# A change to a kernel

A Trainium2 kernel in raw Bass. Each change is traced through the code before it is run; then its result is given, and at the end why.

## The inputs

From the reference program:

~~~python
kernel_name = 'mk_macaron_d2_jaxref_r8_3252b5'
~~~

The reference program's inputs, by name, type and shape:

~~~text
L0_attn_x: float32 [16, 256, 128]
L0_attn_w_qkv: float32 [384, 128]
L0_attn_w_gated: float32 [128, 128]
L0_attn_w_proj: float32 [128, 128]
L0_attn_gn_weight: float32 [128]
L0_attn_gn_bias: float32 [128]
L0_ffn_rW1: float32 [128, 512]
L0_ffn_rb1: float32 [512]
L0_ffn_rW2: float32 [512, 512]
L0_ffn_rb2: float32 [512]
L0_ffn_rW3: float32 [512, 8]
L0_ffn_rb3: float32 [8]
L0_ffn_eW1: float32 [8, 128, 512]
L0_ffn_eb1: float32 [8, 512]
L0_ffn_eW2: float32 [8, 512, 128]
L0_ffn_eb2: float32 [8, 128]
L1_attn_w_qkv: float32 [384, 128]
L1_attn_w_proj: float32 [128, 128]
L1_attn_b_proj: float32 [128]
L1_ffn_wq: float32 [128, 128]
L1_ffn_wk: float32 [128, 128]
L1_ffn_wv: float32 [128, 128]
L1_ffn_wp: float32 [128, 128]
L1_ffn_wo: float32 [128, 128]
L1_ffn_ln1_g: float32 [128]
L1_ffn_ln1_b: float32 [128]
L1_ffn_ln2_g: float32 [128]
L1_ffn_ln2_b: float32 [128]
L1_ffn_sel_w: float32 [128, 32]
L1_ffn_keys: float32 [32, 128, 128]
L1_ffn_values: float32 [32, 128, 128]
~~~

## The kernel

This version passes the check below. Parts that the changes do not touch are left out, as marked.

~~~python
from contextlib import ExitStack
import numpy as np
import concourse.bass as bass
from concourse import mybir
F32 = mybir.dt.float32
F32R = mybir.dt.float32r
BF16 = mybir.dt.bfloat16
U32 = mybir.dt.uint32
I32 = mybir.dt.int32
ALU = mybir.AluOpType
ACT = mybir.ActivationFunctionType
AX = mybir.AxisListType
P = 128
B, T, C = 16, 256, 128
TT = T // P
H, HD = 16, 8
QUAD = 4
E0, HID, CAP = 8, 512, 40
KH = HID // P
E1, TOPK = 32, 4
SORTS, FILL = 2, 8
SHARE = B * T // SORTS
TILES = SHARE * TOPK // P + E1
# ... lines 24 to 30 stand in the diff
ROWS = 96
KROWS = ROWS + 3 * H // 2
QSLOT = (0, 0, 0, 1, 1, 2)
KSLOT = (0, 1, 2, 0, 1, 0)
RUNS = ((0, 3), (3, 2), (5, 1))
class Ring:
    def __init__(self, psum, filled, emptied, per, banks):
        self.psum, self.filled, self.emptied, self.per, self.banks = psum, filled, emptied, per, banks
    def nth(self, item, k):
        return item[0] * self.per + k + 1
    def bank(self, item, k):
        return self.psum[:, (item[1] * self.per + k) % self.banks, :]
    def done(self, item, k):
        return self.nth(item, k) + self.banks
class Pool_:
    def __init__(self, nc, ctx, tag):
        self.nc, self.ctx, self.tag, self.sems = nc, ctx, tag, []
        ctx.callback(self.clear)
    def clear(self):
        if self.sems:
            self.nc.clear_and_free_semaphores(self.sems)
            self.nc.all_engine_barrier()
    def sb(self, name, shape, dt=F32):
        return self.ctx.enter_context(self.nc.sbuf_tensor(f"{self.tag}_{name}", shape, dt))
    def ps(self, name, shape, dt=F32):
        return self.ctx.enter_context(self.nc.psum_tensor(f"{self.tag}_{name}", shape, dt))
    def sem(self, name):
        self.sems.append(self.nc.alloc_semaphore(f"{self.tag}_{name}"))
        return self.sems[-1]
def is_first(s, at=0):
    return isinstance(s, int) and s == at
def within(s, first, last):
    return not isinstance(s, int) or first <= s <= last
def before(item, n=1):
    return (item[0] - n, (item[1] + n) % 2)
def after(item):
    return (item[0] + 1, (item[1] + 1) % 2)
def routed_ffn(nc, tag, x_sb, k, w):
    G, GT, NB = B // 2, 4, 4
    S = E0 * CAP
    CHUNKS = [(first, min(P, S - first)) for first in range(0, S, P)]
    NW, WHOLE, LEFT = len(CHUNKS), S // P, S % P
    XW = NB * CAP
    W = GT * P
    HR, KR = 4, 3
    x_g = x_sb[:, :, :].rearrange("p (g t) c -> p g t c", t=GT)
    with ExitStack() as ctx:
        a = Pool_(nc, ctx, tag)
        xn = a.sb("xn", [P, 2, GT, C])
        stats, mv = a.sb("stats", [P, GT, 6]), a.sb("mv", [P, GT, 2])
        veps, rstd = a.sb("veps", [P, GT]), a.sb("rstd", [P, GT])
        xt = a.sb("xt", [P, W])
        xt_hi, xt_lo = a.sb("xt_hi", [P, W], F32R), a.sb("xt_lo", [P, W], F32R)
        h1 = a.sb("h1", [P, KH, W])
        h1_hi, h1_lo = a.sb("h1_hi", [P, KH, W], F32R), a.sb("h1_lo", [P, KH, W], F32R)
        h2 = a.sb("h2", [P, KH, W])
        lp = a.sb("lp", [P, W])
        lg, ex, sc = [a.sb(n, [P, GT, E0]) for n in ("lg", "ex", "sc")]
        top, den = a.sb("top", [P, GT]), a.sb("den", [P, GT])
        best, left = a.sb("best", [P, GT, 8]), a.sb("left", [P, GT, E0])
        mask = a.sb("mask", [P, GT, E0], BF16)
        off, pos = a.sb("off", [P, GT, E0]), a.sb("pos", [P, GT, E0])
# ... lines 93 to 164 left out
        def _(pe):
# ... lines 166 to 276 left out
            def turn_weights(g):
                pe.wait_ge(g_ready, g + 1)
                for t in range(GT):
                    EXPERT[t % 2].free(pe, "weights", (g, t))
                    whole = d[:, t * E0:(t + 1) * E0, :].rearrange("p e s -> p (e s)")
                    for v, (first, rows) in enumerate(CHUNKS):
                        mm = nc.tensor.transpose(EXPERT[t % 2].bank("weights", (g, t))[0:rows, v * P:(v + 1) * P],
                                                 whole[:, first:first + rows], k.ident)
                    mm.then_inc(EXPERT[t % 2].filled, 1)
            def turn_slots(q):
                ea.done(pe, "out", (q, 2))
                ev.done(pe, "out", (q, 3))
                for b in range(NB):
                    EXPERT[b % 2].free(pe, "eos", (q, b))
                    whole = eot[:, b, :, :].rearrange("p e s -> p (e s)")
                    for v, (first, rows) in enumerate(CHUNKS):
                        mm = nc.tensor.transpose(EXPERT[b % 2].bank("eos", (q, b))[0:rows, v * P:(v + 1) * P],
                                                 whole[:, first:first + rows], k.ident)
# ... lines 295 to 512 left out
        def _(dve):
# ... lines 514 to 564 left out
            def pick(g):
# ... lines 566 to 574 left out
                for t in range(GT):
                    last = nc.vector.match_replace(left[:, t, :], best[:, t, :], sc[:, t, :], -1.0)
                last.then_inc(best_step, 1)
            def mark(g):
                dve.wait_ge(best_step, g * 3 + 3)
                nc.vector.tensor_scalar(mask[:, :, :], left[:, :, :], 0.0, None, ALU.is_lt).then_inc(mask_step, 1)
# ... lines 581 to 776 left out
class Desk:
# ... lines 778 to 780 left out
    def _place(self, it, name):
        s = it[0]
        present = [n for n, first, number in self.fills if within(s, first, first + number - 1)]
        n = sum(1 for u in range(s) for _, first, number in self.fills if within(u, first, first + number - 1))
# ... lines 785 to 843 left out
def retention(nc, tag, x_sb, k, io):
# ... lines 845 to 847 left out
    with ExitStack() as ctx:
# ... lines 849 to 868 left out
        y_ps = a.ps("y", [P, 2, 512])
# ... lines 870 to 910 left out
        def _(pe):
# ... lines 912 to 932 left out
            def values(i, r):
# ... lines 934 to 940 left out
                for j in range(QUAD):
                    q = slice(j * QUAD * HD, (j + 1) * QUAD * HD)
                    nc.tensor.matmul(y_ps[q, i % 2, 0:T], vm[:, i % VB, 0, r, q], att[:, n % AR, j, :],
                                     start=(r == 0), stop=False, skip_group_check=True)
                for j in range(QUAD):
                    q = slice(j * QUAD * HD, (j + 1) * QUAD * HD)
                    mm = nc.tensor.matmul(y_ps[q, i % 2, P:T], vm[:, i % VB, 1, r, q], att1[:, n % AR, j, :],
# ... lines 948 to 1024 left out
        def _(act):
# ... lines 1026 to 1033 left out
            def small(s, n):
# ... lines 1035 to 1049 left out
                if i is not None:
# ... lines 1051 to 1053 left out
                    nc.scalar.activation(yn[:, :], y_ps[:, i % 2, 0:T], ACT.Identity, bias=nb[:, 0:1], scale=ga[:, 0:1])\
# ... lines 1055 to 1102 left out
        def _(dve):
# ... lines 1104 to 1121 left out
            def small(s, n):
# ... lines 1123 to 1141 left out
                if i is not None:
                    dve.wait_ge(av_done, (i + 1) * QUAD)
                    nc.vector.bn_stats(ystats[:, :], y_ps[:, i % 2, 0:T]).then_inc(y_stats, 1)
# ... lines 1145 to 1245 left out
def positions_weights(nc, a, io, w):
# ... lines 1247 to 1252 left out
    def load(sp):
# ... lines 1254 to 1261 left out
        for first, run in RUNS:
            for u in range(2):
                sp.dma_start(w.ws[first * HD:(first + run) * HD, u, :, :].rearrange("s h f -> s (h f)"),
# ... lines 1265 to 1279 left out
def relative_ffn(nc, tag, x_sb, k, w, io, ahead=None, then=None, out=None):
    with ExitStack() as ctx:
        opening = Opening(nc, Pool_(nc, ctx, f"{tag}o"), k, w, io) if out is None else \
            Opening(nc, Pool_(nc, ctx, f"{tag}o"), k, w, io, 1, SENT)
# ... lines 1284 to 1293 left out
class Forerun:
    COUNT = 2
    QK, REST = (14, 27), (17, 29)
    def __init__(self, nc, a, tag, x_sb, k, io, room):
# ... lines 1298 to 1301 left out
        words = room[:, :, :].rearrange("p t c -> p (t c)")
# ... lines 1303 to 1417 left out
def plain_attention(nc, tag, x_sb, k, io, begun, lead, room, w):
# ... lines 1419 to 1421 left out
    HALF = H // 2
# ... lines 1423 to 1425 left out
    with ExitStack() as ctx:
# ... lines 1427 to 1435 left out
        vm = room[:, 1, :, :].rearrange("p (v t r) c -> p v t r c", v=VB, t=TT)
# ... lines 1437 to 1440 left out
        pts = (a.sb("pts", [P, TT, QUAD, T]),
               room[:, 0, 0:2 * TT * QUAD, :].rearrange("p e c -> p (e c)").rearrange("p (t j q) -> p t j q", t=TT, j=QUAD))
# ... lines 1443 to 1445 left out
        y_ps = a.ps("y", [P, 512])
# ... lines 1447 to 1465 left out
        back = room[:, 0, E1 - RB * TOPK:E1, :].rearrange("p (n k) c -> p n k c", k=TOPK)
# ... lines 1467 to 1474 left out
        def at(s, n, slot, first=0):
            i = batch(s, slot // NS) if n == slot % NS else None
            return i if i is not None and i >= first else None
# ... lines 1478 to 1526 left out
        def _(pe):
# ... lines 1528 to 1557 left out
            def values(i, r):
# ... lines 1559 to 1566 left out
                for t in range(TT):
                    for j in range(QUAD):
                        q = slice(j * QUAD * HD, (j + 1) * QUAD * HD)
                        mm = nc.tensor.matmul(y_ps[q, r // 2 * T:(r // 2 + 1) * T], vm[:, i % VB, t, r, q], pts[r % 2][:, t, j, :],
# ... lines 1571 to 1666 left out
        def _(act):
# ... lines 1668 to 1688 left out
            def small(s, n):
# ... lines 1690 to 1703 left out
                if i is not None:
# ... lines 1705 to 1707 left out
                    copy(y_sb[:, :, :].rearrange("p h t -> p (h t)"), y_ps[:, :]).then_inc(y_copied, 1)
# ... lines 1709 to 1855 left out
        def _(pool):
# ... lines 1857 to 1867 left out
            def split_maxima(i, half):
# ... lines 1869 to 1873 left out
                first, second, third = (mf[:, half, :, n * HALF:(n + 1) * HALF] for n in range(3))
# ... lines 1875 to 1878 left out
                nc.gpsimd.tensor_tensor(first, whole, r1[:, :, :], ALU.subtract).then_inc(split, 1)
# ... lines 1880 to 1935 left out
            def clear_values():
# ... lines 1937 to 1939 left out
                for first in (16, 2 * C):
                    nc.gpsimd.memset(bass.AP(whole.tensor, whole.offset + first, [list(whole.ap[0]), [QUAD * C, VB * TT], [C + 1, 2],
# ... lines 1942 to 2025 left out
    def normal_tokens(self, act, i):
        act.wait_ge(self.ln_shift, i + 1)
        for t in range(TT):
            self.nc.scalar.activation(self.src[:, i, t, :], self.x_b[:, i, t, :], ACT.Identity, scale=self.rstd[:, 0, t:t + 1],
                                      bias=self.nb[:, 0, t:t + 1]).then_inc(self.src_ready, 1)
    def normal_twice(self, act, i):
        act.wait_ge(self.ln_shift, i + 1)
        for t in range(TT):
            self.nc.scalar.activation(self.xn[:, t, :], self.x_b[:, i, t, :], ACT.Identity, scale=self.rstd[:, 1, t:t + 1],
                                      bias=self.nb[:, 1, t:t + 1]).then_inc(self.xn_ready, 1)
    def turn_tokens(self, pe, i, bank):
        for t in range(TT):
            mm = self.nc.tensor.transpose(bank[:, t * P:(t + 1) * P], self.xn[:, t, :], self.k.ident)
        return mm
    def project_heads(self, pe, i, bank):
        if i == 0:
            pe.wait_ge(self.loaded, self.loads)
            pe.wait_ge(self.wq_scaled, 1)
        for u in range(2):
            mm = self.nc.tensor.matmul(bank[:, u * T:(u + 1) * T], self.wq[:, u, :], self.xt[:, :], start=True, stop=True)
        return mm
    def project_values(self, pe, i, bank):
        for t in range(TT):
            mm = self.nc.tensor.matmul(bank[:, t * P:(t + 1) * P], self.xt[:, t * P:(t + 1) * P], self.wq[:, 2, :], start=True,
                                       stop=True)
        return mm
    def take_tokens(self, act, i, bank):
        if i == 0:
            act.wait_ge(self.w.small_loaded, self.w.small_count)
        return self.nc.scalar.activation(self.xt[:, :], bank[:, 0:T], ACT.Identity, scale=self.w.ln[:, 0:1], bias=self.w.ln[:, 1:2])
    def take_heads(self, act, i, bank):
        if i:
            act.wait_ge(self.rest1, i)
        if i >= 2:
            act.wait_ge(self.bounced, (i - 1) * BOUNCED)
        self.nc.scalar.activation(self.qk[:, :, :].rearrange("p u t -> p (u t)"), bank, ACT.Copy)
        return self.nc.scalar.activation(self.parts[:, i % 2, 0, :, :], bank.rearrange("p (u t) -> p u t", u=2), ACT.Copy)
    def take_values(self, act, i, bank):
        if i == 0:
            act.wait_ge(self.vm_zero, 1)
        for t in range(TT):
            last = self.nc.scalar.activation(heads_of((self.vm, i % 2, t)),
                                             bank[:, t * P:(t + 1) * P].rearrange("p (j r d) -> p r j d", r=QUAD, d=HD), ACT.Copy)
        return last
    def rest_of_heads(self, eng, i):
        eng.tensor_tensor(self.rest[:, :, :], self.qk[:, :, :], self.parts[:, i % 2, 0, :, :], ALU.subtract)\
            .then_inc(self.rest1, 1)
    def second_part(self, act, i):
        act.wait_ge(self.rest1, i + 1)
        self.nc.scalar.activation(self.parts[:, i % 2, 1, :, :], self.rest[:, :, :], ACT.Copy).then_inc(self.part2, 1)
    def third_part(self, eng, i):
        eng.wait_ge(self.part2, i + 1)
        eng.tensor_tensor(self.parts[:, i % 2, 2, :, :], self.rest[:, :, :], self.parts[:, i % 2, 1, :, :],
                                     ALU.subtract).then_inc(self.parts_ready, 1)
class Opening:
    X2B = 4
    STEPS = 7
    DISPATCHED = 16 * TT * TOPK
    def __init__(self, nc, a, k, w, io, sorts=SORTS, number=B):
        self.nc, self.k, self.w, self.io, self.a = nc, k, w, io, a
        self.batches, self.before = number, number // sorts
        self.share, self.offset = (SHARE, k.offset) if number == B else (WIDE, k.wide)
# ... lines 2088 to 2095 stand in the diff
        self.stats, self.mv = a.sb("stats", [P, TT, 6]), a.sb("mv", [P, TT, 2])
        self.veps, self.rstd = a.sb("veps", [P, TT]), a.sb("rstd", [P, TT])
        self.sel, self.best = a.sb("sel", [P, TT, E1]), a.sb("best", [P, TT, 8])
        self.half, self.row = w.half, w.row
        self.index, self.number = a.sb("index", [P, TT, 8], U32), a.sb("number", [P, TT, TOPK])
        self.one = a.sb("one", [P, TT, TOPK, E1])
        self.mask, self.sums = a.sb("mask", [P, TT, E1], BF16), a.sb("sums", [P, SORTS, E1], BF16)
        self.place, self.at = a.sb("place", [P, TT, E1]), a.sb("at", [P, TT, TOPK])
        self.over, self.count = a.sb("over", [E1, self.share // P]), a.sb("count", [E1, 1])
        self.spread, self.ends = a.sb("spread", [E1, P], BF16), a.sb("ends", [E1, 2 * E1], BF16)
        self.passed, self.width = a.sb("passed", [P, E1]), a.sb("width", [P, E1])
        self.pair, self.table = a.sb("pair", [P, 2]), a.sb("table", [1, SORTS, 2 * P], I32)
        self.spare = a.sb("spare", [P, 2])
        (self.s1_stats, self.s1_aggr, self.s1_veps, self.s1_rstd, self.s1_minus, self.s1_shift, self.x2_ready, self.gate_step,
         self.mask_ready, self.counted, self.sums_ready, self.place_step, self.row_ready, self.table_step, self.table_turn,
         self.table_ready, self.fetched, self.gates_ready) = [a.sem(n) for n in (
             "s1_stats s1_aggr s1_veps s1_rstd s1_minus s1_shift x2_ready gate_step mask_ready counted sums_ready place_step row_ready "
             "table_step table_turn table_ready fetched gates_ready").split()]
        self.sent = [a.sem(f"sent{n}") for n in range(self.X2B)]
    def fetch(self, sp):
        for n, name in enumerate(("keys", "values")):
            sp.dma_start(self.kv[:, n, :, :], self.io[name]).then_inc(self.fetched, 16)
    def root(self, pool, i):
        nc, k = self.nc, self.k
        pool.wait_ge(self.s1_aggr, i + 1)
        if i:
            pool.wait_ge(self.x2_ready, i * TT)
        nc.gpsimd.tensor_tensor(self.veps[:, :], self.mv[:, :, 1], k.eps[:, 0:TT], ALU.add).then_inc(self.s1_veps, 1)
        pool.wait_ge(self.s1_veps, i + 1)
        nc.gpsimd.tensor_tensor(self.rstd[:, :], self.veps[:, :], k.minus_half[:, 0:TT], ALU.pow).then_inc(self.s1_rstd, 1)
        pool.wait_ge(self.s1_rstd, i + 1)
        nc.gpsimd.tensor_tensor(self.veps[:, :], self.mv[:, :, 0], self.rstd[:, :], ALU.mult).then_inc(self.s1_minus, 1)
        pool.wait_ge(self.s1_minus, i + 1)
        nc.gpsimd.tensor_tensor(self.nb[:, :], self.veps[:, :], k.minus_one[:, 0:TT], ALU.mult).then_inc(self.s1_shift, 1)
    def normal(self, act, i):
        act.wait_ge(self.s1_shift, i + 1)
        if i >= self.X2B:
            act.wait_ge(self.sent[i % self.X2B], i // self.X2B * self.DISPATCHED)
        for t in range(TT):
            self.nc.scalar.activation(self.x2[:, i % self.X2B, t, :], self.s1[:, t, :], ACT.Identity, scale=self.rstd[:, t:t + 1],
                                      bias=self.nb[:, t:t + 1]).then_inc(self.x2_ready, 1)
    def turn_tokens(self, pe, i, bank):
        pe.wait_ge(self.x2_ready, i * TT + TT)
        for t in range(TT):
            mm = self.nc.tensor.transpose(bank[:, t * P:(t + 1) * P], self.x2[:, i % self.X2B, t, :], self.k.ident)
        return mm
    def tokens(self, i):
        return self.x2s[:, :] if i < self.batches else self.x2d[:, (i - self.batches) * T:(i - self.batches + 1) * T]
    def take_tokens(self, act, i, bank):
        return self.nc.scalar.activation(self.tokens(i), bank[:, 0:T], ACT.Identity, scale=self.w.ln[:, 2:3], bias=self.w.ln[:, 3:4])
    def select(self, pe, i, bank):
        for t in range(TT):
            mm = self.nc.tensor.matmul(bank[:, t * E1:(t + 1) * E1], self.tokens(i)[:, t * P:(t + 1) * P], self.w.selw[:, :], start=True,
                                       stop=True)
        return mm
    def take_selection(self, act, i, bank):
        if i:
            act.wait_ge(self.gate_step, (i - 1) * self.STEPS + (4 if i - 1 < self.batches else self.STEPS))
        return self.nc.scalar.activation(self.sel[:, :, :].rearrange("p t e -> p (t e)"), bank[:, 0:TT * E1], ACT.Exp, scale=-1.0)
    def gate_sum(self, dve, i):
        self.nc.vector.tensor_scalar(self.sel[:, :, :], self.sel[:, :, :], 1.0, None, ALU.add).then_inc(self.gate_step, 1)
    def gate_inverse(self, dve, i):
        dve.wait_ge(self.gate_step, i * self.STEPS + 1)
        self.nc.vector.reciprocal(self.sel[:, :, :], self.sel[:, :, :]).then_inc(self.gate_step, 1)
    def gate_best(self, dve, i):
        dve.wait_ge(self.gate_step, i * self.STEPS + 2)
        self.nc.vector.memset(self.spare[:, 0:1], 0.0)
        for t in range(TT):
            last = self.nc.vector.max(self.best[:, t, :], self.sel[:, t, :])
        last.then_inc(self.gate_step, 1)
    def gate_left(self, dve, i):
        dve.wait_ge(self.gate_step, i * self.STEPS + 3)
        self.nc.vector.memset(self.best[:, :, TOPK:8], -1.0).then_inc(self.gate_step, 1)
        dve.wait_ge(self.gate_step, i * self.STEPS + 4)
        for t in range(TT):
            last = self.nc.vector.match_replace(self.left[:, t, :], self.best[:, t, :], self.sel[:, t, :], 0.0)
        last.then_inc(self.gate_step, 1)
    def gate_kept(self, dve, i):
        dve.wait_ge(self.gate_step, i * self.STEPS + 5)
        half, first = (i - self.batches) // TT, (i - self.batches) % TT * TT
        self.nc.vector.tensor_tensor(self.gates[half][:, first:first + TT, :], self.sel[:, :, :], self.left[:, :, :], ALU.subtract)\
            .then_inc(self.gate_step, 2)
        dve.wait_ge(self.gate_step, (i + 1) * self.STEPS)
        dve.sem_inc(self.gates_ready, 1)
    def gate_index(self, dve, i):
        dve.wait_ge(self.gate_step, i * self.STEPS + 3)
        self.nc.vector.memset(self.spare[:, 1:2], 0.0)
        for t in range(TT):
            last = self.nc.vector.max_index(self.index[:, t, :], self.best[:, t, :], self.sel[:, t, :])
        last.then_inc(self.gate_step, 1)
    def gate_number(self, dve, i):
        dve.wait_ge(self.gate_step, i * self.STEPS + 4)
        self.nc.vector.tensor_scalar(self.half[:, i * TT:(i + 1) * TT, :], self.best[:, :, 0:TOPK], 0.5, None, ALU.mult)
        self.nc.vector.tensor_copy(self.number[:, :, :], self.index[:, :, 0:TOPK]).then_inc(self.gate_step, 1)
    def gate_one(self, dve, i):
        dve.wait_ge(self.gate_step, i * self.STEPS + 5)
        if i:
            dve.wait_ge(self.counted, 2 * i)
        numbers = self.k.iota32.unsqueeze(1).to_broadcast([P, TT * TOPK, E1])
        self.nc.vector.tensor_tensor(self.one[:, :, :, :].rearrange("p t k e -> p (t k) e"), numbers,
                                     self.number[:, :, :].rearrange("p t k -> p (t k)").unsqueeze(2).to_broadcast([P, TT * TOPK, E1]),
                                     ALU.is_equal).then_inc(self.gate_step, 1)
    def gate_mask(self, dve, i):
# ... lines 2199 to 2241 left out
    def send(self, pool, i, n):
# ... lines 2243 to 2246 left out
        self.nc.gpsimd.indirect_dma_start(self.w.slots, bass.IndirectOffsetOnAxis(ap=self.row[:, i * TT + t, c:c + 1], axis=0),
                                          self.x2[:, i % self.X2B, t, :], None).then_inc(self.sent[i % self.X2B], 16)
# ... lines 2249 to 2285 left out
def relative_attention(nc, tag, x_sb, k, io, w, opening, lead=None):
    x_b = x_sb[:, :, :].rearrange("p (b t) c -> p b t c", t=TT)
    NR, RRS, AHEAD, RAW = 16, 8, 5, 4
    SB, TURN = 2, 2
    VALUES = TURN + 5
    with ExitStack() as ctx:
# ... lines 2292 to 2301 left out
        tmp = w.room[:, 0:2 * 2 * TT, :].rearrange("p (n u t) c -> p n u (t c)", n=2, u=2)
# ... lines 2303 to 2309 left out
        y_ps = a.ps("y", [P, 512])
        desk = Desk(a.ps("desk", [P, 1, 512]), a.sem("desk_filled"), a.sem("desk_emptied"),
                    [("count", 5, opening.batches), ("rz", 3, B), ("v", 1, B), ("o", 3, B), ("xt", 0, B), ("qk", 0, B), ("x2t", 3, B),
# ... lines 2313 to 2326 left out
        def relating(it, n, ahead=AHEAD):
# ... lines 2328 to 2332 left out
        def later_than(b, first):
            return not isinstance(b[0], int) or b[0] >= first
        def kept(e):
# ... lines 2336 to 2340 left out
        def placed(it):
            return it[0] - 5 if 0 <= it[0] - 5 < min(B - 2, opening.batches) else None
# ... lines 2343 to 2362 left out
        def _(pe):
# ... lines 2364 to 2403 left out
            def values(b, r):
# ... lines 2405 to 2408 left out
                for st in range(TT):
                    for j in range(QUAD):
                        q = slice(j * QUAD * HD, (j + 1) * QUAD * HD)
                        mm = nc.tensor.matmul(y_ps[q, 0:T], vm[:, b[0] % 2, st, r, q], pts[:, r % 2, st, j, :],
# ... lines 2413 to 2415 left out
            def small(it, n):
# ... lines 2417 to 2438 left out
                if n == AT["x2t"] and e and kept(e):
                    opening.turn_tokens(pe, e[0], fill(it, "x2t")).then_inc(desk.filled, 1)
                if n == AT["sel"] and e and kept(e):
# ... lines 2442 to 2486 left out
        def _(act):
# ... lines 2488 to 2507 left out
            def small(it, n):
# ... lines 2509 to 2525 left out
                if n == 9 and e and kept(e):
# ... lines 2527 to 2531 left out
                if n == AT["x2t"] and e and kept(e):
                    opening.take_tokens(act, e[0], taken(it, "x2t")).then_inc(desk.emptied, 1)
                if n == AT["sel"] and e and kept(e):
# ... lines 2535 to 2540 left out
            def rounded(it, n):
                b, hs = relating(it, n, AHEAD - 1)
# ... lines 2543 to 2556 left out
        def _(dve):
# ... lines 2558 to 2574 left out
            def small(it, n):
# ... lines 2576 to 2592 left out
                if n in GATES and 0 <= it[0] - 4 < min(B - 1, opening.batches):
                    GATES[n](dve, it[0] - 4)
                if n in KEPT and opening.batches <= it[0] - 4 < B - 1:
# ... lines 2596 to 2616 left out
                if e:
# ... lines 2618 to 2624 left out
                    if n == VALUES - 3:
                        dve.wait_ge(av_done, (i + 1) * QUAD)
                        dve.wait_ge(desk.emptied, desk.done(it, "rz"))
                        nc.vector.tensor_tensor(yn[:, :], y_ps[:, 0:T], rzb[:, :], ALU.mult).then_inc(yn_ready, 1)
# ... lines 2629 to 2647 left out
                    if n == 15 and kept(e):
# ... lines 2649 to 2662 left out
            def rest_of_fourth(it, n):
                b, hs = relating(it, n, AHEAD - 2)
# ... lines 2665 to 2681 left out
        def _(pool):
# ... lines 2683 to 2694 left out
            def small(it, n):
                b, p, e = new(it), prep(it), finish(it)
                if e and n == 7 and kept(e):
# ... lines 2698 to 2700 left out
                if n in range(0, 12, 2) and 0 <= it[0] - 6 < min(B - 3, opening.batches):
# ... lines 2702 to 2705 left out
            def shared(it, n):
# ... lines 2707 to 2709 left out
                b, hs = relating(it, n, AHEAD - 2)
# ... lines 2711 to 2718 left out
def mixture(nc, tag, x_sb, k, w, opening, then):
    PER, AHEAD, GB = TILES // QUARTET, 8, 8
    ROUNDS = SORTS * PER
    XB, YB, W = 8, 6, QUARTET * P
    LATE, SPLIT, LAG = B - 1, 3, 4
    NT = B * TT
    with ExitStack() as ctx:
# ... lines 2726 to 2730 left out
        x_ps, h_ps, t_ps, y_ps = [a.ps(n, [P, 512]) for n in ("x_ps", "h_ps", "t_ps", "y_ps")]
        side, first = a.ps("side", [P, 512]), a.ps("first", [P, 512])
# ... lines 2733 to 2739 left out
        MIXED = [PER + 9 + 4 * i for i in range(4)]
        TURN, COUNT, SELECT, LAST_COUNT, COUNTS, ENDS, TABLE = range(1, 8)
        x_t = x_sb[:, :, :]
        def all_sent(eng, batches):
            for n in range(opening.X2B):
                eng.wait_ge(opening.sent[n], len(range(n, batches, opening.X2B)) * opening.DISPATCHED)
# ... lines 2746 to 2752 left out
        def _(sp):
# ... lines 2754 to 2772 left out
            for r in range(ROUNDS + AHEAD):
                if r < ROUNDS:
                    load(r)
                if r >= AHEAD:
                    store(r - AHEAD)
            for n in range(YB):
                sp.wait_ge(y_out[n], 16 * QUARTET * (ROUNDS // YB))
# ... lines 2780 to 2783 left out
        def _(pe):
            experts = {}
            def turn_x(r):
# ... lines 2787 to 2789 left out
                for n in range(QUARTET):
                    mm = nc.tensor.transpose(x_ps[:, n * P:(n + 1) * P], xr[:, r % XB, n, :], k.ident)
# ... lines 2792 to 2807 left out
            def output(r):
# ... lines 2809 to 2811 left out
                for n in range(QUARTET):
                    mm = nc.tensor.matmul(y_ps[:, n * P:(n + 1) * P], ht[:, r % 2, n * P:(n + 1) * P],
# ... lines 2814 to 2829 left out
            for r in range(ROUNDS + 3):
                if r < ROUNDS:
# ... lines 2832 to 2835 left out
                if 0 <= r - 1 < ROUNDS:
                    hidden(r - 1)
                if 0 <= r - 2 < ROUNDS:
# ... lines 2839 to 2842 left out
            if then is not None:
                for e in range(E1):
                    then.tensor(pe, e, first[:, :])
        @block.scalar
        def _(act):
            def take_x(r):
# ... lines 2849 to 2851 left out
                nc.scalar.activation(xt[:, r % 2, :], x_ps[:, :], ACT.Identity, scale=w.ln[:, 2:3], bias=w.ln[:, 3:4]).then_inc(xt_ready, 1)
# ... lines 2853 to 2858 left out
            for r in range(ROUNDS + LAG):
                if r < ROUNDS:
# ... lines 2861 to 2869 left out
            if then is not None:
                for e in range(E1):
                    then.scalar(act, e, first[:, :])
        @block.vector
        def _(dve):
# ... lines 2875 to 2879 left out
            def take_y(r):
# ... lines 2881 to 2883 left out
                nc.vector.tensor_copy(y[:, r % YB, :, :].rearrange("p n c -> p (n c)"), y_ps[:, :]).then_inc(y_ready, 1)
# ... lines 2885 to 2935 left out
                    dve.wait_ge(side_filled, TABLE)
                    opening.sort_table(dve, 1, side[:, :]).then_inc(opening.table_ready, 1)
            for r in range(ROUNDS + 3):
                if 0 <= r - 1 < ROUNDS:
                    take_hidden(r - 1)
                if 0 <= r - 2 < ROUNDS:
                    take_turned(r - 2)
                if r >= 3:
                    take_y(r - 3)
                late(r)
                if r in MIXED:
                    mix(MIXED.index(r))
            if then is not None:
                for e in range(E1):
                    if e == 0:
                        dve.wait_ge(mixed, then.COUNT * TT * TOPK)
                    if e in BETWEEN:
                        mix(len(MIXED) + BETWEEN.index(e))
                    then.vector(dve, e)
            else:
                for i in range(len(MIXED), B):
                    mix(i)
        @block.gpsimd
        def _(pool):
            def fetch(n):
                if n >= GB:
                    pool.wait_ge(mixed, ((n - GB) // TT + 1) * TT * TOPK)
                for c in range(TOPK):
                    nc.gpsimd.indirect_dma_start(back[:, n % GB, c, :], None, w.slots,
                                                 bass.IndirectOffsetOnAxis(ap=opening.row[:, n, c:c + 1], axis=0)).then_inc(fetched[n % GB], 16)
            opening.root(pool, LATE)
            for i in (LATE - 2, LATE - 1, LATE):
                for n in range(2 if i == LATE - 2 else 0, TT * TOPK):
                    opening.send(pool, i, n)
            for sort in range(SORTS if then is None else 1):
                for n in range(YB):
                    pool.wait_ge(y_out[n], 16 * QUARTET * len(range(n, (sort + 1) * PER, YB)))
                for n in range(sort * NT // SORTS, (sort + 1) * NT // SORTS):
                    fetch(n)
            if then is not None:
                for e in range(E1):
                    then.gpsimd(pool, e)
def last_mixture(nc, tag, x_sb, k, w, opening, out):
    AHEAD, GB = 8, 8
    ROUNDS = (SENT * T * TOPK // P + E1) // QUARTET
    XB, YB, W = 8, 6, QUARTET * P
    LATE, SPLIT, LAG = B - 1, 3, 4
    NT = SENT * TT
    GROUP = W // P
    GROUPS = (B * TT - NT) // GROUP
    N = GROUPS * E1
    LOADED, LB, HB, OUT_LAG = 4, 2, 3, 2
    with ExitStack() as ctx:
        a = Pool_(nc, ctx, tag)
        a.sems, opening.a.sems = opening.a.sems, []
        xr, y = a.sb("xr", [P, XB, QUARTET, C]), a.sb("y", [P, YB, QUARTET, C])
        xt, h, ht = a.sb("xt", [P, 2, W]), a.sb("h", [P, 2, W]), a.sb("ht", [P, 2, W])
        back = a.sb("back", [P, GB, TOPK, C])
        gt, gate = a.sb("gt", [E1, GROUPS, W]), a.sb("gate", [P, LB, LOADED, W])
        kept, yt = a.sb("kept", [P, HB, W]), a.sb("yt", [P, W])
        scratch = nc.dram_tensor(f"{tag}_gates", (GROUPS, E1, W), F32, kind="Internal").ap()
# ... lines 2997 to 3003 stand in the diff
            "mixed gt_stored kept_made kept_ready kept_used sum_ready sum_turned finished stored").split()]
        x_in = [a.sem(f"x_in{n}") for n in range(XB)]
        y_out = [a.sem(f"y_out{n}") for n in range(YB)]
        gate_in = [a.sem(f"gate_in{n}") for n in range(LB)]
# ... lines 3008 to 3015 stand in the diff
                eng.wait_ge(opening.sent[n], len(range(n, batches, opening.X2B)) * opening.DISPATCHED)
        def registers(eng, name, r, part):
            held = [eng.alloc_register(f"{tag}_{name}{r}_{n}") for n in range(QUARTET)]
            eng.load(held, opening.table[0:1, 0, part * P + r * QUARTET:part * P + (r + 1) * QUARTET])
            last = SORTS * REGION - P if part == 0 else (E1 - 1) * P
            return [eng.snap(reg, donate=True, min_val=0, max_val=last) for reg in held]
        @block.sync
        def _(sp):
            rows = {}
            def load(r):
                if r == 0:
                    sp.wait_ge(opening.table_ready, 1)
                    all_sent(sp, SENT)
                rows[r] = registers(sp, "row", r, 0)
                if r >= XB:
                    sp.wait_ge(x_turned, r - XB + 1)
                for n in range(QUARTET):
                    sp.dma_start(xr[:, r % XB, n, :], w.slots[bass.ds(rows[r][n], P), :]).then_inc(x_in[r % XB], 16)
            def store(r):
                sp.wait_ge(y_ready, r + 1)
                for n in range(SPLIT, QUARTET):
                    sp.dma_start(w.slots[bass.ds(rows[r][n], P), :], y[:, r % YB, n, :]).then_inc(y_out[r % YB], 16)
            def store_gates(g):
                sp.wait_ge(side_taken, GATES + g)
                sp.dma_start(scratch[g], gt[:, g, :]).then_inc(gt_stored, 16)
            def load_gates(q):
                g, e = divmod(q * LOADED, E1)
                if e == 0:
                    sp.wait_ge(gt_stored, 16 * (g + 1))
                if q >= LB:
                    sp.wait_ge(kept_ready, (q - LB + 1) * LOADED)
                sp.dma_start(gate[:, q % LB, :, :], scratch[g, e:e + LOADED, :].partition_broadcast(P)).then_inc(gate_in[q % LB], 16)
            def store_tokens(first):
                sp.dma_start(out.rearrange("b (t p) c -> p (b t) c", p=P)[:, first:first + GROUP, :], x_t[:, first:first + GROUP, :])\
                    .then_inc(stored, 16)
            def store_mixed(g):
                sp.wait_ge(mixed, (g + 1) * GROUP * TOPK)
                store_tokens(g * GROUP)
            for r in range(ROUNDS + AHEAD):
                if r < ROUNDS:
                    load(r)
                if r >= AHEAD:
# ... lines 3058 to 3078 stand in the diff
        @block.tensor
        def _(pe):
            experts = {}
            def turn_x(r):
                pe.wait_ge(x_in[r % XB], 16 * QUARTET * (r // XB + 1))
                if r:
                    pe.wait_ge(xt_ready, r)
                for n in range(QUARTET):
                    mm = nc.tensor.transpose(x_ps[:, n * P:(n + 1) * P], xr[:, r % XB, n, :], k.ident)
                mm.then_inc(x_turned, 1)
            def hidden(r):
                pe.wait_ge(xt_ready, r + 1)
                if r:
                    pe.wait_ge(h_ready, r)
                for n in range(QUARTET):
                    mm = nc.tensor.matmul(h_ps[:, n * P:(n + 1) * P], xt[:, r % 2, n * P:(n + 1) * P],
                                          keys[:, bass.ds(experts[r][n], P)], start=True, stop=True)
                mm.then_inc(h_made, 1)
            def turn_h(r):
                pe.wait_ge(h_ready, r + 1)
                if r:
                    pe.wait_ge(ht_ready, r)
                for n in range(QUARTET):
                    mm = nc.tensor.transpose(t_ps[:, n * P:(n + 1) * P], h[:, r % 2, n * P:(n + 1) * P], k.ident)
                mm.then_inc(h_turned, 1)
            def output(r):
                pe.wait_ge(ht_ready, r + 1)
                if r:
                    pe.wait_ge(y_ready, r)
                for n in range(QUARTET):
                    mm = nc.tensor.matmul(y_ps[:, n * P:(n + 1) * P], ht[:, r % 2, n * P:(n + 1) * P],
                                          values[:, bass.ds(experts[r][n], P)], start=True, stop=True)
                mm.then_inc(y_made, 1)
            def late(r):
                if r == 1:
                    opening.turn_tokens(pe, LATE, side[:, :]).then_inc(side_filled, 1)
                if r == 4:
                    pe.wait_ge(side_taken, TURN)
                    opening.select(pe, LATE, side[:, :]).then_inc(side_filled, 1)
                if r in TURNS:
                    g = TURNS[r]
                    pe.wait_ge(opening.gates_ready, (g + 1) * GROUP // TT)
                    pe.wait_ge(side_taken, SELECT + g)
                    for t in range(GROUP):
                        mm = nc.tensor.transpose(side[0:E1, t * P:(t + 1) * P], opening.gates[g][:, t, :], k.ident)
                    mm.then_inc(side_filled, 1)
            def keep(n):
                g, e = divmod(n, E1)
                if n >= HB:
                    pe.wait_ge(kept_ready, n - HB + 1)
                nc.tensor.matmul(kept_ps[n % HB], keys[:, e * P:(e + 1) * P], opening.x2d[:, g * W:(g + 1) * W], start=True, stop=True)\
                    .then_inc(kept_made, 1)
            def add(n):
                g, e = divmod(n, E1)
                pe.wait_ge(kept_ready, n + 1)
                nc.tensor.matmul(sum_ps[g], values[:, e * P:(e + 1) * P], kept[:, n % HB, :], start=(e == 0), stop=(e == E1 - 1))\
                    .then_inc(kept_used, 1)
            def turn_sums(g):
                pe.wait_ge(sum_ready, g + 1)
                if g:
                    pe.wait_ge(finished, g)
                for t in range(GROUP):
                    mm = nc.tensor.transpose(t_ps[:, t * P:(t + 1) * P], yt[:, t * P:(t + 1) * P], k.ident)
                mm.then_inc(sum_turned, 1)
            keys, values = [opening.kv[:, n, :, :].rearrange("p e c -> p (e c)") for n in range(2)]
            for r in range(ROUNDS + 3):
                if r < ROUNDS:
                    if r == 0:
                        pe.wait_ge(opening.table_ready, 1)
                    experts[r] = registers(nc.tensor, "expert", r, 1)
                    turn_x(r)
                if 0 <= r - 1 < ROUNDS:
                    hidden(r - 1)
                if 0 <= r - 2 < ROUNDS:
                    turn_h(r - 2)
                if r >= 3:
                    output(r - 3)
                late(r)
            pe.wait_ge(y_ready, ROUNDS)
            for n in range(N + OUT_LAG):
                if n < N:
                    keep(n)
                if n >= OUT_LAG:
                    add(n - OUT_LAG)
                if n % E1 == OUT_LAG + 3 and n >= E1:
                    turn_sums(n // E1 - 1)
            turn_sums(GROUPS - 1)
        @block.scalar
        def _(act):
            def take_x(r):
                act.wait_ge(x_turned, r + 1)
                if r >= 2:
                    act.wait_ge(h_made, r - 1)
                nc.scalar.activation(xt[:, r % 2, :], x_ps[:, :], ACT.Identity, scale=w.ln[:, 2:3], bias=w.ln[:, 3:4]).then_inc(xt_ready, 1)
            def store(r):
                rows = registers(nc.scalar, "row", r, 0)
                act.wait_ge(y_ready, r + 1)
                for n in range(SPLIT):
                    nc.scalar.dma_start(w.slots[bass.ds(rows[n], P), :], y[:, r % YB, n, :]).then_inc(y_out[r % YB], 16)
            opening.normal(act, LATE)
            for r in range(ROUNDS + LAG):
                if r < ROUNDS:
                    take_x(r)
                if r >= LAG:
                    store(r - LAG)
                if r == 1:
                    act.wait_ge(side_filled, TURN)
                    opening.take_tokens(act, LATE, side[:, :]).then_inc(side_taken, 1)
                if r == 4:
                    act.wait_ge(side_filled, SELECT)
                    opening.take_selection(act, LATE, side[:, :]).then_inc(side_taken, 1)
                if r in TURNS:
                    act.wait_ge(side_filled, GATES + TURNS[r])
                    nc.scalar.activation(gt[:, TURNS[r], :], side[0:E1, :], ACT.Copy).then_inc(side_taken, 1)
            for g in range(GROUPS):
                act.wait_ge(kept_used, (g + 1) * E1)
                if g:
                    act.wait_ge(sum_turned, g)
                nc.scalar.activation(yt[:, :], sum_ps[g], ACT.Copy).then_inc(sum_ready, 1)
        @block.vector
        def _(dve):
# ... lines 3200 to 3204 left out
            def take_y(r):
# ... lines 3206 to 3208 left out
                nc.vector.tensor_copy(y[:, r % YB, :, :].rearrange("p n c -> p (n c)"), y_ps[:, :]).then_inc(y_ready, 1)
# ... lines 3210 to 3231 left out
            def weigh(n):
# ... lines 3233 to 3238 left out
                nc.vector.scalar_tensor_tensor(kept[:, n % HB, :], kept_ps[n % HB], 0.0, gate[:, q % LB, n % LOADED, :], ALU.max,
                                               ALU.mult).then_inc(kept_ready, 1)
            def residual(g):
                first = NT + g * GROUP
                dve.wait_ge(sum_turned, g + 1)
                nc.vector.scalar_tensor_tensor(x_t[:, first:first + GROUP, :], t_ps[:, :].rearrange("p (t c) -> p t c", c=C), 0.5,
                                               x_t[:, first:first + GROUP, :], ALU.mult, ALU.add).then_inc(finished, 1)
            for r in range(ROUNDS + 3):
                if 0 <= r - 1 < ROUNDS:
                    take_hidden(r - 1)
                if 0 <= r - 2 < ROUNDS:
# ... lines 3250 to 3253 left out
            for n in range(N):
# ... lines 3255 to 3257 left out
                if n in MIXED:
                    mix(MIXED.index(n))
            for i in range(SENT):
                if MIXED[i] >= N:
                    mix(i)
            residual(GROUPS - 1)
        @block.gpsimd
        def _(pool):
# ... lines 3266 to 3272 left out
            for n in range(YB):
                pool.wait_ge(y_out[n], 16 * QUARTET * len(range(n, ROUNDS, YB)))
            for n in range(NT):
# ... lines 3276 to 3304 left out
def load_x(nc, k, x, x_sb, w):
    with ExitStack() as ctx:
        a = Pool_(nc, ctx, "load")
        table_in = a.sem("table_in")
        x_t, first = x.rearrange("b (t p) c -> p (b t) c", p=P), 4
        def load_rest(sp):
            sp.dma_start(x_sb[:, first:, :], x_t[:, first:, :]).then_inc(k.x_rest, 16)
# ... lines 3312 to 3314 left out
        def _(sp):
            sp.dma_start(k.table[:, :], k.source).then_inc(table_in, 16)
            sp.dma_start(x_sb[:, 0:first, :], x_t[:, 0:first, :]).then_inc(k.x_first, 16)
# ... lines 3318 to 3359 left out
def program(nc, io, stages=(1, 2, 3, 4, 5, 6)):
    with ExitStack() as ctx:
# ... lines 3362 to 3378 left out
        with ExitStack() as early:
            b = Pool_(nc, early, "a5b")
            w.half, w.row = b.sb("half", [P, B * TT, TOPK]), b.sb("row", [P, B * TT, TOPK], U32)
            w.room = b.sb("room", [P, 25, P])
            begun = Forerun(nc, b, "a5b", x_sb, k, io, w.room)
            relative_ffn(nc, "f4", x_sb, k, w, io, then=begun)
            relative_ffn(nc, "f6", x_sb, k, w, io, lambda lead, room: plain_attention(nc, "a5", x_sb, k, io, begun, lead, room, w),
# ... lines 3386 to 3452 left out
~~~

## The check

Each version is built for the chip and then run in the instruction-level simulator with its race detector on. The run must end, and the outputs must be finite and agree with the reference within bounds. A version can fail by a data race, a semaphore race, a deadlock, NaN or inf, wrong values, a read of memory that it has not written, or a refusal by the build. The simulator fills memory that was never written with NaN and refuses most reads of bytes that still belong to an earlier tile.

## Change 1, to the kernel above

~~~diff
--- before.py
+++ after.py
@@ -24,7 +24,7 @@
 QUARTET = 4
 REGION = E1 * SHARE + E1 * P
 BEFORE = B // SORTS
-SENT = 12
+SENT = 10
 WIDE = SENT * T
 EPS = 1e-5
 SLOTS = 6
@@ -2088,8 +2088,8 @@
         if number < B:
             kept = B - number
             self.x2d = w.room[:, 8:8 + kept * TT, :].rearrange("p n c -> p (n c)")
-            self.gates = w.room[:, 16, :].rearrange("p (n e) -> p n e", e=E1), w.room[:, 17, :].rearrange("p (n e) -> p n e", e=E1)
-            self.left = w.room[:, 18, 0:TT * E1].rearrange("p (t e) -> p t e", e=E1)
+            self.gates = [w.room[:, 20 + n, :].rearrange("p (n e) -> p n e", e=E1) for n in range(kept // TT)]
+            self.left = w.room[:, 23, 0:TT * E1].rearrange("p (t e) -> p t e", e=E1)
         self.kv = a.sb("kv", [P, 2, E1, P])
         self.x2, self.x2s = a.sb("x2", [P, self.X2B, TT, C]), a.sb("x2s", [P, T])
         self.s1, self.nb = a.sb("s1", [P, TT, C]), a.sb("nb", [P, TT])
@@ -2997,7 +2997,7 @@
         x_ps, h_ps, t_ps, y_ps = [a.ps(n, [P, 512]) for n in ("x_ps", "h_ps", "t_ps", "y_ps")]
         side, first = a.ps("side", [P, 512]), a.ps("first", [P, 512])
         spare = a.ps("spare", [P, 2, 512])
-        kept_ps, sum_ps = [spare[:, 0, :], spare[:, 1, :], x_ps[:, :]], [first[:, :], y_ps[:, :]]
+        kept_ps, sum_ps = [spare[:, 0, :], spare[:, 1, :], x_ps[:, :]], [first[:, :], y_ps[:, :], first[:, :]]
         (x_turned, xt_ready, h_made, h_ready, h_turned, ht_ready, y_made, y_ready, side_filled, side_taken, mixed,
          gt_stored, kept_made, kept_ready, kept_used, sum_ready, sum_turned, finished, stored) = [a.sem(n) for n in (
             "x_turned xt_ready h_made h_ready h_turned ht_ready y_made y_ready side_filled side_taken "
@@ -3008,8 +3008,8 @@
         fetched = [a.sem(f"fetched{n}") for n in range(GB)]
         block = ctx.enter_context(nc.Block())
         TURN, SELECT, GATES = 1, 2, 3
-        TURNS = {7: 0, 12: 1}
-        MIXED = [6 * i + 10 for i in range(SENT)]
+        TURNS = {7: 0, 10: 1, 13: 2}
+        MIXED = [8 * i + 12 for i in range(SENT)]
         x_t = x_sb[:, :, :]
         def all_sent(eng, batches):
             for n in range(opening.X2B):
@@ -3058,21 +3058,22 @@
                     store(r - AHEAD)
                 if r - AHEAD in TURNS:
                     store_gates(TURNS[r - AHEAD])
-                if r - AHEAD == 20:
+                if r == ROUNDS + 1:
                     for q in range(LB):
                         load_gates(q)
             for n in range(YB):
                 sp.wait_ge(y_out[n], 16 * QUARTET * len(range(n, ROUNDS, YB)))
             for q in range(LB, N // LOADED):
                 load_gates(q)
-                if q >= 6 and q % 3 == 0:
-                    store_mixed(q // 3 - 2)
-            sp.wait_ge(finished, 1)
-            store_tokens(NT)
+                if q >= 10 and q % 4 == 2:
+                    store_mixed((q - 10) // 4)
+                if q == 14 or q == 22:
+                    sp.wait_ge(finished, q // 8)
+                    store_tokens(NT + (q // 8 - 1) * GROUP)
             for g in range(4, NT // GROUP):
                 store_mixed(g)
-            sp.wait_ge(finished, 2)
-            store_tokens(NT + GROUP)
+            sp.wait_ge(finished, GROUPS)
+            store_tokens(NT + (GROUPS - 1) * GROUP)
             for n in range(LB):
                 sp.wait_ge(gate_in[n], 16 * (N // LOADED // LB))
             sp.wait_ge(stored, 16 * (B * TT // GROUP))
~~~

### Trace

1. Hunks in order.
 - `SENT` goes 12 to 10, so `WIDE` goes 3072 to 2560. Everything sized by `opening.batches` moves, including the `sent` counts.
 - `Opening.__init__`: `x2d` grows, and `gates` and `left` move in `w.room`; `gates` becomes a list.
 - `sum_ps` gains a third entry, bank `first`.
 - `TURNS` gains a third entry; `MIXED` is respaced.
 - Sync queue: the first `load_gates` trigger, the store schedule and the final `finished` count.

2. Sizes from `SENT = 10`.
 - `kept = 16 - 10 = 6`; `NT = 20`; `GROUP = 512 // 128 = 4`; `GROUPS = (32 - 20) // 4 = 3`; `N = 96`.
 - `ROUNDS = (10*256*4//128 + 32) // 4 = (80 + 32) // 4 = 28`, against 32 before.
 - `registers` reads up to `27*4 + 4 = 112` of the 128 columns in each table part, so it stays inside.
 - `over` becomes [32, 20]. The code that fills it, and `k.wide`, is left out.

3. Does the room layout overlap itself?
 - `x2d` takes rows 8 to 19 (`kept * TT = 12`). `gates` takes 20, 21, 22. `left` takes 64 columns of row 23. The room has 25 rows, so all fit.
 - `tmp = w.room[:, 0:2 * 2 * TT, :]` takes rows 0 to 7, so it is disjoint.
 - Each gate row is 128 = 4 x 32. `gate_kept` uses `half = (i - 10) // 2`, which gives 0,0,1,1,2,2 for i = 10 to 15, with `first` 0 or 2. All three halves are written.
 - How `Forerun` splits the same room is left out; nothing printed conflicts.

4. Which batches are sent, and who waits on that? The sends run on gpsimd under `if n in range(0, 12, 2) and 0 <= it[0] - 6 < min(B - 3, opening.batches)`. The bound is min(13, 10) = 10, so batches 0 to 9 are sent.
 - Each `send` does `.then_inc(self.sent[i % self.X2B], 16)`, `TT*TOPK = 8` times per batch, which is 128 = `DISPATCHED`.
 - Final totals: `sent[0]` from 0,4,8 is 384; `sent[1]` from 1,5,9 is 384; `sent[2]` from 2,6 is 256; `sent[3]` from 3,7 is 256.
 - `all_sent(sp, SENT)` uses `len(range(n, 10, 4))` = 3,3,2,2, which agrees with these totals.

5. `normal` has another wait on the same semaphores: `if i >= self.X2B: act.wait_ge(self.sent[i % self.X2B], i // self.X2B * self.DISPATCHED)`. Do the kept batches stay within the totals?
 - i = 4: `sent[0] >= 128`, from batch 0. Met.
 - i = 10: `sent[2] >= 256`, from 2 and 6. Met.
 - i = 11: `sent[3] >= 256`, from 3 and 7. Met.
 - i = 12: `sent[0] >= 384`, from 0, 4, 8. Met.
 - i = 13: `sent[1] >= 384`, from 1, 5, 9. Met.
 - i = 14: `sent[2] >= 384`. The third contribution would be batch 10, which is now kept. The total stops at 256.
 - i = 15: `sent[3] >= 384`. The third would be batch 11, also kept now. The total stops at 256.
 - With `SENT = 12`, batches 10 and 11 were sent and gave exactly 384 on both. The formula therefore held at 12 and does not at 10.

6. Is `normal` certainly reached with such an i?
 - In `last_mixture` the scalar block prints `opening.normal(act, LATE)` with `LATE = B - 1 = 15`, unconditionally and before its round loop. That is the `sent[3] >= 384` wait.
 - The attention call for i = 14 sits in left-out lines near `if n == 9 and e and kept(e):`. If made there, it would stop earlier still.

7. Could anything else raise `sent[3]` to 384?
 - The only printed increment of `sent` is in `send`. Lines 3266 to 3272 of the gpsimd block are left out.
 - A late send there would have to cover batch 11 or 15, whose tokens this version handles densely through `x2d`. `all_sent(sp, SENT)` and the `NT = SENT * TT` fetch count also limit sorting to ten batches.
 - The semaphores are allocated by `self.sent = [a.sem(...)]` for this `Opening`, after `Pool_.clear` has cleared and freed those of the earlier one, so no count carries over.

8. What stops behind it?
 - The scalar queue sits at the wait, so `take_x(0)` never issues and `xt_ready` stays 0.
 - PE passes `turn_x(0)`, then halts: `hidden(0)` needs `xt_ready >= 1`.
 - Vector never gets `h_made`; sync waits on `y_ready`. Nothing downstream can release scalar.

9. `sum_ps[2]` reuses `first`. Does `add(64)` with `start=True` overwrite sums that scalar still reads?
 - Scalar reads `sum_ps[0]` and raises `sum_ready`. PE's `turn_sums(0)` waits `sum_ready >= 1` at n = 37 (37 % 32 = 5), ahead of `add(64)` at n = 66 on the same queue. Ordered.

10. Sync schedule, had it been reached.
 - Loads: q = 0, 1 at r = 29 (below `ROUNDS + AHEAD = 36`), then 2 to 23. `gate_in` gets 12 increments per slot, matching `N // LOADED // LB`.
 - `store_gates` runs at r = 15, 18, 21, all before r = 29.
 - `store_mixed`: q = 10, 14, 18, 22 give g = 0 to 3, then g = 4. `store_tokens` starts at 20, 24, 28. Eight stores of 4 cover 32 tiles, matching `B * TT // GROUP`.
 - At q = 10, `mixed >= 16` needs mixes at n = 12 and 20, whose gates are q = 3 and 5, already loaded. At q = 22, `mixed >= 64` needs n = 68 and `finished >= 2` needs `turn_sums(1)` at n = 69, within loaded q = 17. No cycle there.

11. `MIXED` runs 12 to 84, all below 96. `TURNS` 7, 10, 13 wait on `SELECT + g` = 2, 3, 4, and scalar's takes supply those in order.

12. Weighing. The layout, banks and store schedule close. The `normal` wait does not: for batch 15, and also 14 if called, it demands 384 where the semaphore ends at 256. This holds on every schedule and stalls scalar before the mixture starts, ahead of any late numerical effect. The forecast is a hang, with the left-out gpsimd lines the only residual doubt.

Verdict before the run: it deadlocks (chance of passing: 4 in 100).

### Result

The version deadlocked.

~~~text
DeadlockException: Deadlock detected!
simulate(): machine quiescent with 29 timeline(s) still parked — deadlock:
  core 0 I-42368: parked on SemWait { wait: SyncWait { sync_type: semaphore, id: 166, ant_name: Some("f6a_sr_emptied"), wait_mode: sem_ge_imm, wait_value: Some(252), wait_reg: None }, receive_overhead_ns: 29 }
  core 0 I-45099: parked on SemWait { wait: SyncWait { sync_type: semaphore, id: 143, ant_name: Some("f6o_sent2"), wait_mode: sem_ge_imm, wait_value: Some(384), wait_reg: None }, receive_overhead_ns: 8 }
[cut]
~~~

## Trying a fix

Step 5 found it: `f6o_sent2` waiting for 384 is `normal` at i = 14, where sends total 256. The printed `f6a_sr_emptied` wait for 252 is likely downstream; the list is cut. The wait must count only sent predecessors, as `all_sent` does; this also cures i = 15.

~~~diff
--- before.py
+++ after.py
@@ -2131,5 +2131,5 @@
         act.wait_ge(self.s1_shift, i + 1)
         if i >= self.X2B:
-            act.wait_ge(self.sent[i % self.X2B], i // self.X2B * self.DISPATCHED)
+            act.wait_ge(self.sent[i % self.X2B], len(range(i % self.X2B, min(i, self.batches), self.X2B)) * self.DISPATCHED)
         for t in range(TT):
             self.nc.scalar.activation(self.x2[:, i % self.X2B, t, :], self.s1[:, t, :], ACT.Identity, scale=self.rstd[:, t:t + 1],
~~~

Batches 14 and 15 now wait for 256, and every earlier count is unchanged. Their `x2` slots last held batches 10 and 11, read only by transposes that `take_tokens` on the same scalar queue likely follows, so no overwrite should race. The hang may have hidden a second fault: the left-out vector lines must call `residual` for the first two groups, and other users of rows 19 to 23 of the room are partly left out. Chance of passing: 66 in 100.

The patched version passed the check.

The run confirms that counting only sent predecessors ends the wait and that no second fault shows in the check; the patched version was not run on a chip. The patch cures the fault: batches 14 and 15 now ask for increments really issued, with no order added and nothing of the change given up. That their slots are free of earlier reads rests partly on left-out scalar and PE lines, as the forecast's "likely" says.

## Why change 1 failed

The rule comes from the code: a wait above everything ever added cannot end. `i // self.X2B` takes every earlier batch in the slot to have been sent. At `SENT = 12` batches 10 and 11 were sent, which gave slots 2 and 3 the third batch that it counts. On a chip the queue would hang too; the Trainium skill's page on debugging hangs lists unsatisfiable semaphore waits as a cause.

The trace in hindsight. Step 5 decided it, and its totals hold.

Step 8 is false in "then halts: `hidden(0)`": `turn_x(1)` comes first on PE and already waits for `xt_ready` 1. The message names no engine, but by the code the wait in question is scalar's for batch 14, so the scalar queue never came to batch 15's wait, where step 8 starts.

Step 6 left batch 14 open because its call is not printed; the result settles that it is made and met first. Step 7 rested on left-out gpsimd lines, where a late send could have hidden; the passing run needed no such send.

The counts in steps 2, 9 and 10 recount correctly. Step 4's totals agree with `DISPATCHED`, but its quoted `range(0, 12, 2)` has only six values and its body is not printed, so the eight sends per batch do not follow from that line alone.

To carry over. When a change moves the boundary between batches that raise a semaphore and batches that do not, recompute every closed-form wait on it for each slot's last users, against the increments really issued.
